# A change to a kernel

A Trainium2 kernel in raw Bass. Each change is traced through the code before it is run; then its result is given, and at the end why.

## The inputs

From the reference program:

~~~python
kernel_name = 'mk_xattn_ffn_d1_seqx_r4_39b0d5'
~~~

The reference program's inputs, by name, type and shape:

~~~text
x: float32 [2, 1024, 256]
ctx_1024: float32 [2, 64, 256]
fside_BxS2_0: float32 [2, 64]
L0_xattn_in_proj_weight: float32 [768, 256]
L0_xattn_in_proj_bias: float32 [768]
L0_xattn_out_proj_weight: float32 [256, 256]
L0_xattn_out_proj_bias: float32 [256]
L0_ffn_gate_w: float32 [8, 256]
L0_ffn_expert_bias: float32 [8]
L0_ffn_w1: float32 [8, 256, 704]
L0_ffn_w2: float32 [8, 704, 256]
L0_ffn_w3: float32 [8, 256, 704]
~~~

## The kernel

This version passes the check below. Parts that the changes do not touch are left out, as marked.

~~~python
from contextlib import ExitStack
import concourse.bass as bass
from concourse import mybir
ALU = mybir.AluOpType
ACT = mybir.ActivationFunctionType
F32 = mybir.dt.float32
F16 = mybir.dt.float16
I32 = mybir.dt.int32
AX = mybir.AxisListType
P = 128
LN_EPS = 1e-5
TINY = 1.2e-38
def xattn_moe(nc, x, ctx_in, abundance, w_in, b_in, w_out, b_out, gate_w, expert_bias, w1, w2, w3, out):
    B, N, D = x.shape
    S2 = ctx_in.shape[1]
    HD = 16
    H = D // HD
    E, _, F = w1.shape
    KD = D // P
    KF = (F + P - 1) // P
    FL = F - (KF - 1) * P
    UT = N // P
    T = B * UT
    TOK = B * N
    SL = H * S2
    HS = SL // 2
    TOPK = 2
    J = (TOK * TOPK + E * (P - 1)) // P
    NOUT = HD + 1
# ... lines 30 to 36 left out
    with ExitStack() as stack:
        def sb(name, shape, dt=F32):
            return stack.enter_context(nc.sbuf_tensor(name, shape, dt))
# ... lines 40 to 59 left out
        take = Region(arena)
        xs = take(T * D).rearrange("p (t d) -> p t d", t=T)
        kb = take(B * SL, F16).rearrange("p (b c n) -> p b c n", b=B, c=H // 2)
        wq_hi, wq_lo = (take(KD * D, F16).rearrange("p (k n) -> p k n", k=KD) for _ in range(2))
        xT = [take(2 * KD * P, F16).rearrange("p (c t) -> p c t", t=P) for _ in range(2)]
        q16 = [take(SL, F16) for _ in range(2)]
        qT = [take(SL, F16).rearrange("p (c t) -> p c t", t=P) for _ in range(2)]
        take = Region(w_hi[:, (E - 1) * WE:E * WE].bitcast(F32))
        prob = [take(SL) for _ in range(2)]
        take = Region(w_lo[:, (E - 1) * WE:E * WE].bitcast(F32))
        probT = [take(SL) for _ in range(2)]
        xn = [sb(f"xn{i}", [P, D]) for i in range(2)]
        xn2 = [sb(f"xn2{i}", [P, D]) for i in range(2)]
        x16 = [sb(f"x16{i}", [P, 2 * D], F16)[:, :] for i in range(2)]
        take = Region(arena)
# ... lines 75 to 79 left out
        take = Region(arena, T * D)
# ... lines 81 to 95 left out
        take = Region(arena)
# ... lines 97 to 104 left out
        y_sb = [xn2[i][:, :] for i in range(2)]
        score_w = sb("score_w", [P, E])
        slot_score = [sb(f"slot_score{i}", [P, 1]) for i in range(2)]
# ... lines 108 to 113 stand in the diff
        before_half = sb("before_half", [P, P], F16)
# ... lines 115 to 120 left out
        gateT = sb("gateT", [P, KD, E])
        woT = sb("woT", [P, KD, D])
# ... lines 123 to 125 left out
        take = Region(w_hi[:, 3 * WE:(E - 1) * WE].bitcast(F32))
        prep = take(6 * D).rearrange("p (r d) -> p r d", r=6)
        wo_n = take(2 * D).rearrange("p (r d) -> p r d", r=2)
        ctx_n = take(D)
        wkT = take(KD * D).rearrange("p (k n) -> p k n", k=KD)
        wvT = take(KD * D).rearrange("p (k n) -> p k n", k=KD)
# ... lines 132 to 138 stand in the diff
        key_share = take(H)
        key_bias = take(H)
        pair_half = take(2)
        bv_row = take(D)[0:1]
        take = Region(w_lo[:, 3 * WE:(E - 1) * WE].bitcast(F32))
# ... lines 144 to 150 left out
        LN_GROUPS = [(0, 2), (2, 4), (4, 8), (8, T)]
# ... lines 152 to 157 left out
        st2 = sb("st2", [P, 6])
        mv2 = sb("mv2", [P, 2])
        rs2 = sb("rs2", [P, 1])
        ve2 = sb("ve2", [P, 1])
        nmr2 = sb("nmr2", [P, 1])
# ... lines 163 to 166 left out
        xn2T = sb("xn2T", [P, KD * P])
        logits = sb("logits", [P, T, E])
        sel16 = sb("sel16", [P, T, E], F16)
        bank = [stack.enter_context(nc.psum_tensor(f"bank{i}", [P, 512], F32)) for i in range(2)]
# ... lines 171 to 183 stand in the diff
            route exp_in exp_out silu_table scores_in selected prefix_ps oneh_ready slots_ps get_ready put_ready experts_ready
# ... lines 185 to 188 left out
        xn2_st = [s["xn2_st0"], s["xn2_st1"]]
        x2_st = [s["x2_st0"], s["x2_st1"]]
# ... lines 191 to 205 stand in the diff
        PIECES = []
# ... lines 207 to 210 left out
        for kind in (0, 1, 0, 1):
# ... lines 212 to 217 stand in the diff
        assert len({p[:3] for p in PIECES}) == len(PIECES) == 4 * E and {p[0] for p in PIECES[LATE:]} == {E - 1}
# ... lines 219 to 225 left out
        def load_piece(queue, n):
            e, g, kind, buf = PIECES[n]
            dst, loaded = stage[kind][buf], w_loads[kind][buf]
            if kind == 0:
                queue.dma_start(dst.rearrange("p (k f) -> p k f", k=KD), (w1, w3)[g][e].rearrange("(k p) f -> p k f", p=P))\
                    .then_inc(loaded, 16)
                return
            c0 = g * KF // 2 * P
            full = KF // 2 - g
            queue.dma_start(dst[:, 0:full * D].rearrange("p (c d) -> p c d", c=full),
                            w2[e][c0:c0 + full * P, :].rearrange("(c p) d -> p c d", p=P)).then_inc(loaded, 16)
            for r in range(2 * g):
                queue.dma_start(dst[r * FL:(r + 1) * FL, full * D:W2H], w2[e][F - FL:F, :]).then_inc(loaded, 16)
# ... lines 239 to 241 left out
        def here(t, lag):
            return 0 <= t - lag < T
# ... lines 244 to 251 left out
        def carry(eng):
# ... lines 253 to 259 stand in the diff
        def _(sp):
            sp.dma_start(ctx_n, ctx_in.rearrange("b s d -> (b s) d")).then_inc(s["ctx_load"], 16)
            w_in_v = w_in.rearrange("(r p) d -> p r d", p=P)
            for b in range(B):
                sp.dma_start(xs[:, b, :], x[b, 0:P, :]).then_inc(s["x_first"], 16)
            sp.dma_start(prep[:, 2:6, :], w_in_v[:, 2:6, :]).then_inc(s["wkv_load"], 16)
            sp.dma_start(prep[:, 0:2, :], w_in_v[:, 0:2, :]).then_inc(s["wq_load"], 16)
# ... lines 267 to 321 stand in the diff
            for b in range(B):
# ... lines 323 to 353 left out
        def _(pool):
# ... lines 355 to 375 left out
                pool.tensor_scalar(ve_all[:, a:b], mv_all[:, a:b, 1], LN_EPS, None, ALU.add).then_inc(s["ln1_ve"], 1)
                pool.wait_ge(s["ln1_ve"], group)
                pool.tensor_tensor(rs_all[:, a:b], ve_all[:, a:b], neg_half[:, a:b], ALU.pow).then_inc(s["ln1_rstd"], 1)
                pool.wait_ge(s["ln1_rstd"], group)
                pool.tensor_tensor(ve_all[:, a:b], mv_all[:, a:b, 0], rs_all[:, a:b], ALU.mult).then_inc(s["ln1_prod"], 1)
                pool.wait_ge(s["ln1_prod"], group)
                pool.tensor_scalar(nmr_all[:, a:b], ve_all[:, a:b], -1.0, None, ALU.mult).then_inc(s["ln1_shift"], 1)
# ... lines 383 to 411 left out
            def weights_low(number, staged, cols):
                pool.wait_ge(s["whi"], number + 1)
                pool.tensor_tensor(w_lo[:, cols], staged[:, :], w_hi[:, cols], ALU.subtract).then_inc(s["wlo"], 1)
            def piece_low(n):
# ... lines 416 to 429 stand in the diff
                    pool.wait_ge(s["ln1_shift"], 4)
                if here(t, 3):
                    bt = t - 3
                    pool.wait_ge(s["ln2_mv"], bt + 1)
                    pool.tensor_scalar(ve2[:, :], mv2[:, 1:2], LN_EPS, None, ALU.add).then_inc(s["ln2_ve"], 1)
# ... lines 435 to 477 left out
            def step(j, par):
# ... lines 479 to 482 left out
                if not static or j >= 2:
# ... lines 484 to 490 left out
                    pool.indirect_dma_start(out=acc[:, :],
                                            out_offset=bass.IndirectOffsetOnAxis(ap=put_now[par][:, 0:1], axis=0),
                                            in_=y_sb[par], in_offset=None, compute_op=ALU.add)\
                        .then_inc(s["put_done"], 16)
            expert_steps(pool, step)
# ... lines 496 to 504 stand in the diff
            act.dma_start(gate_n[:, :], gate_w).then_inc(s["row_loads"], 16)
            act.dma_start(bv_row[:, :], b_in[2 * D:3 * D].rearrange("(a n) -> a n", a=1)).then_inc(s["row_loads"], 16)
            act.dma_start(bo_all[:, :], b_out.rearrange("(a n) -> a n", a=1).broadcast_to([P, D]))\
                .then_inc(s["bo_load"], 16)
            act.dma_start(ebias[:, :], expert_bias.rearrange("(a n) -> a n", a=1).broadcast_to([P, E]))\
                .then_inc(s["eb_load"], 16)
            def piece_high(n):
# ... lines 512 to 577 stand in the diff
                    rows = slice(r * S2, (r + 1) * S2)
                    act.activation(v_blk[rows, b, :, r * NOUT:r * NOUT + HD],
                                   v_bank(b)[rows, :].rearrange("p (j r d) -> p j r d", j=8, r=2)[:, :, r, :], ACT.Identity,
# ... lines 581 to 612 stand in the diff
                    probs_across(t - 1, 0)
                if here(t, 2):
                    bt = t - 2
                    act.wait_ge(s["ot_ps"], bt + 1)
# ... lines 617 to 627 stand in the diff
                    probs_across(t - 1, 1)
                if late_step[t]:
                    act.wait_ge(s["pt_ps"], 2 * T)
                for n in late_step[t]:
                    piece_high(n)
# ... lines 633 to 646 left out
            def step(j, par):
                static = isinstance(j, int)
                if not static or j < J:
# ... lines 650 to 652 left out
                    for c in range(2):
                        act.wait_ge(s["h_ps"], 2 * j + c + 1)
                        act.activation(sil[par].rearrange("p (c n) -> p c n", c=2)[:, c, :], h1_ps[:, c, :], ACT.Silu,
                                       scale=slot_score[par][:, 0:1]).then_inc(s["silu_done"], 1)
# ... lines 657 to 664 left out
        def _(dve):
# ... lines 666 to 670 left out
            def first_stats(tt):
                if tt < B:
                    dve.wait_ge(s["x_first"], 16 * B)
                elif tt < 2 * B:
                    dve.wait_ge(s["x_second"], 16 * B)
                elif tt < 3 * B:
                    dve.wait_ge(s[f"x_load{tt - 2 * B}"], 16)
                dve.bn_stats(st_all[:, tt, :], xs[:, tt, :]).then_inc(s["ln1_stats"], 1)
            def first_moments(a, b):
# ... lines 680 to 685 stand in the diff
            dve.wait_ge(s["cols_ps"], 1)
            dve.tensor_copy(cols3, pt_ps2[:, 0:3]).then_inc(s["cols_sb"], 1)
            dve.wait_ge(s["cols_sb"], 1)
            dve.tensor_scalar(ab_log[:, :], cols3[:, 0:1], TINY, None, ALU.max).then_inc(s["ab_floor"], 1)
            dve.tensor_scalar(ab_mask[:, :], cols3[:, 1:3], 0.0, None, ALU.is_gt).then_inc(s["ab_mask_s"], 1)
            dve.wait_ge(s["ctxT_ps"], 1)
            dve.tensor_copy(ctxT, bk6[:, 0:KD * P]).then_inc(s["ctx_sb"], 1)
            dve.wait_ge(s["consts"], N_CONST_MASK)
            dve.tensor_reduce(pair_half, head_mask.rearrange("p (i r) -> p r i", r=2), AX.X, ALU.add)\
# ... lines 695 to 703 stand in the diff
                dve.tensor_tensor(q16_v[:, :, 1, :], bk7[:, 0:D].rearrange("p (c e) -> p c e", e=2 * HD), q16_v[:, :, 0, :],
# ... lines 705 to 728 stand in the diff
            dve.wait_ge(s["ab_log_s"], 1)
            link(dve.tensor_scalar(key_bias, key_share, ab_log[:, 0:1], None, ALU.add))
            dve.wait_ge(s["consts"], N_CONST_EARLY)
            dve.tensor_copy(bias_v[:, :, :, 0], pairs).then_inc(s["k16_bias"], 1)
            dve.wait_ge(s["k16_hi"], 1)
            dve.scalar_tensor_tensor(out=k16_v[:, :, 2, :], in0=k_row.rearrange("p (c e) -> p c e", e=2 * HD),
                                     scalar=HD ** -0.5, in1=k16_v[:, :, 0, :], op0=ALU.mult, op1=ALU.subtract)\
# ... lines 736 to 756 stand in the diff
                ins.then_inc(s["route"], 1)
                dve.wait_ge(s["route"], n_r[0])
            score, ex, biased, rank_e, pos = r_small
            def gate_shift(a, b):
                dve.wait_ge(s["logit_sb"], b)
# ... lines 762 to 774 left out
            def beaten(a, b):
# ... lines 776 to 778 left out
                rlink(dve.tensor_tensor(rank_w[:, a:b], rank_w[:, a:b], tie[:, None, :, :].broadcast_to(shape),
                                        ALU.is_gt))
            def ranks(a, b):
                rlink(dve.tensor_reduce(rank_e[:, a:b, :], rank_w[:, a:b], AX.X, ALU.add))
                dve.tensor_scalar(sel16[:, a:b, :], rank_e[:, a:b, :], float(TOPK), None, ALU.is_lt)\
# ... lines 784 to 794 stand in the diff
                if here(t, 0):
                    sv = sc_ps[t % 2][:, :].rearrange("p (h n) -> p h n", h=H)
                    if t >= 1:
# ... lines 798 to 803 stand in the diff
                    dve.reciprocal(o_inv[:, :], ov[:, :, HD:NOUT].rearrange("p h n -> p (h n)")).then_inc(s["o_recip"], 1)
# ... lines 805 to 807 left out
                    dve.tensor_tensor(o_sb[:, :].rearrange("p (h n) -> p h n", h=H), ov[:, :, 0:HD],
                                      o_inv[:, :, None].broadcast_to([P, H, HD]), ALU.mult).then_inc(s["o_norm"], 1)
                if here(t, 0):
                    dve.wait_ge(s["smax"], t + 1)
                    if t >= 2:
                        dve.wait_ge(s["pt_ps"], 2 * (t - 1))
# ... lines 814 to 825 stand in the diff
                if t == 1:
                    dve.wait_ge(s["bo_load"], 16)
                    dve.wait_ge(s["consts"], N_CONST_PREP)
# ... lines 829 to 831 left out
                    dve.tensor_copy(bo16[:, :], bo_rest).then_inc(s["bo_s"], 1)
# ... lines 833 to 839 left out
                    dve.tensor_copy(logits[:, bt, :], bk6[:, 0:E]).then_inc(s["logit_sb"], 1)
                if t == T + 1:
                    gate_shift(0, EARLY)
                if here(t, 2):
                    bt = t - 2
                    dve.wait_ge(s["attn_ps"], bt + 1)
                    dve.tensor_tensor(xs[:, bt, :], bk6[:, KD * P:2 * KD * P], xs[:, bt, :], ALU.add).then_inc(s["x2_ready"], 1)
                    dve.wait_ge(s["x2_ready"], bt + 1)
# ... lines 848 to 855 stand in the diff
            gate_scores(EARLY, T, 2)
# ... lines 857 to 922 left out
            def step(j, par):
# ... lines 924 to 936 left out
                if not static or j >= 2:
# ... lines 938 to 940 left out
                    dve.tensor_copy(y_sb[par], bk7[:, 0:D]).then_inc(s["y_ready"], 1)
            expert_steps(dve, step)
        @block.tensor
# ... lines 944 to 957 stand in the diff
                    pe.matmul(bk7[:, 0:D], xT[tt % 2][:, k, :], wq_hi[:, k, :], start=k == 0, stop=False)
                    pe.matmul(bk7[:, 0:D], xT[tt % 2][:, KD + k, :], wq_hi[:, k, :], start=False, stop=False)
                    ins = pe.matmul(bk7[:, 0:D], xT[tt % 2][:, k, :], wq_lo[:, k, :], start=False, stop=k == KD - 1)
                ins.then_inc(s["q_ps"], 1)
            def across(o, parts, ready):
                for k in range(KD):
                    for r in range(2):
                        ins = pe.transpose(o[:, k * D + r * P:k * D + (r + 1) * P], parts[:, r, k * P:(k + 1) * P], idt)
# ... lines 966 to 1021 stand in the diff
                    pe.wait_ge(s["q16_lo"], min(t + 3, T))
                    if bt >= 1:
                        pe.wait_ge(s["o_norm"], bt)
                    for j in range(8):
                        ins = pe.matmul(bk7[:, j * 2 * NOUT:(j + 1) * 2 * NOUT], probT[bt % 2][:, j * P:(j + 1) * P],
                                        v_blk[:, bt % 2, j, :], start=True, stop=True)
                    ins.then_inc(s["o_ps"], 1)
# ... lines 1029 to 1034 stand in the diff
                    ins.then_inc(s["logit_ps"], 1)
                if here(t, 1):
                    pe.wait_ge(s["p_exp"], t)
                    probs_over(t - 1, 0)
                if here(t, 2):
                    bt = t - 2
# ... lines 1041 to 1052 stand in the diff
                    if t == 2:
                        pe.wait_ge(s["bo_s"], 1)
                        pe.wait_ge(s["woT_sb"], 1)
                    o = bk6[:, KD * P:2 * KD * P]
# ... lines 1057 to 1061 left out
            def probs_over(bt, c):
# ... lines 1063 to 1067 left out
                for q in range(4):
                    j = 4 * c + q
                    ins = pe.transpose(pt_ps2[:, j * P:(j + 1) * P], prob[bt % 2][:, j * P:(j + 1) * P], idt)
# ... lines 1071 to 1095 left out
            def step(j, par):
                static = isinstance(j, int)
                if not static or j < J:
# ... lines 1099 to 1101 left out
                    for c in range(2):
                        if not static or j >= 1:
                            pe.wait_ge(s["h_ready"], 2 * j - 1 + c)
                        for ps, half in ((h1_ps, 0), (h3_ps, 1)):
                            for k in range(KD):
# ... lines 1107 to 1109 left out
                                ins = pe.matmul(ps[:, c, :], gT[par][:, k, :], w_lo[:, cols], start=False,
                                                stop=k == KD - 1)
                        ins.then_inc(s["h_ps"], 1)
                if not static or j >= 2:
# ... lines 1114 to 1118 left out
                    for c in range(KF):
# ... lines 1120 to 1124 left out
                        ins = pe.matmul(bk7[:, 0:D], hT[par][:, c, :], w_lo[:, cols], start=False, stop=c == KF - 1)
                    ins.then_inc(s["y_ps"], 1)
            expert_steps(pe, step)
N_CONST = 27
# ... lines 1129 to 1135 stand in the diff
def kernel(**inputs):
# ... lines 1137 to 1151 left out
~~~

## The check

Each version is built for the chip and then run in the instruction-level simulator with its race detector on. The run must end, and the outputs must be finite and agree with the reference within bounds. A version can fail by a data race, a semaphore race, a deadlock, NaN or inf, wrong values, a read of memory that it has not written, or a refusal by the build. The simulator fills memory that was never written with NaN and refuses most reads of bytes that still belong to an earlier tile.

## Change 1, to the kernel above

~~~diff
--- before.py
+++ after.py
@@ -108,6 +108,7 @@
         get_now = [sb(f"get_now{i}", [P, 1], I32) for i in range(2)]
         put_now = [sb(f"put_now{i}", [P, 1], I32) for i in range(2)]
         ident = sb("ident", [P, P])
+        ident16 = sb("ident16", [P, P], F16)
         ones16 = sb("ones16", [P, P], F16)
         shares16 = sb("shares16", [P, P], F16)
         low_rows = sb("low_rows", [P, 1])
@@ -132,7 +133,7 @@
         ctxD = take(KD * B * P).rearrange("p (k b r s) -> p k b r s", k=KD, b=B, r=2)
         ctxT = take(KD * P)
         k_row, k_bias, q_bias, kq_prod = (take(D) for _ in range(4))
-        k16, kT = take(SL, F16), take(SL, F16).rearrange("p (c n) -> p c n", n=P)
+        k16 = take(SL, F16)
         gate_n = take(D)[0:E]
         rows3 = take(P)[0:3]
         cols3 = take(3)
@@ -171,13 +172,16 @@
         sc_ps = [stack.enter_context(nc.psum_tensor(f"sc{i}", [P, 1024], F32)) for i in range(2)]
         pt_ps2 = stack.enter_context(nc.psum_tensor("ptps", [P, 1024], F32))
         bk6, bk7 = bank
+        k_ps = sc_ps[1][:, 0:D]
+        kT_ps = sc_ps[1][:, 512:1024].bitcast(F16).rearrange("p (c n) -> p c n", n=P)
+        qT_ps = [sc_ps[i][:, 512:1024].bitcast(F16).rearrange("p (c n) -> p c n", n=P) for i in range(2)]
         h1_ps = sc_ps[0][:, :].rearrange("p (c n) -> p c n", c=2)[:, :, 0:FH]
         h3_ps = sc_ps[1][:, :].rearrange("p (c n) -> p c n", c=2)[:, :, 0:FH]
         names = """consts ctx_load wkv_load wq_load wo_load row_loads kq_load bo_load eb_load x_first x_second x_load0 x_load1
             w_loads00 w_loads01 w_loads10 w_loads11 xn2_st0 xn2_st1 x2_st0 x2_st1 score_st zero_st
             cols_ps cols_sb ctxT_ps ctx_sb wkT_ps wkT_sb wvT_ps wvT_sb woT_ps woT_sb gT_ps gT_sb wqT_ps wq_hi_s wq_lo_s
-            k_ps k_row_s k16_hi k16_lo k16_bias kt_in kb_dve v_ps v_sb ab_floor ab_mask_s ab_log_s prep_dve bo_s
-            ln1_stats ln1_mv ln1_ve ln1_rstd ln1_prod ln1_shift xn_first xn_ready xh_hi xh_lo xt_in0 xt_in1 q_ps q16_hi q16_lo
+            k_ps k_row_s k16_hi k16_lo k16_bias kt_ps kb_dve qt_ps qt_sb v_ps v_sb ab_floor ab_mask_s ab_log_s prep_dve bo_s
+            ln1_stats ln1_mv ln1_ve ln1_rstd ln1_prod ln1_shift xn_first xn_ready ident16_s rows_load xt_ps xt_hi xt_lo q_ps q16_hi q16_lo
             qt_in0 qt_in1 s_ps smax ssub p_exp pt_ps pt_sb
             o_ps o_recip o_norm ot_ps ot_sb attn_ps x2_ready ln2_stats ln2_mv ln2_ve ln2_rstd ln2_shift xn2_ready
             x2t_ps x2t_sb logit_ps logit_sb whi wlo
@@ -191,15 +195,16 @@
         gathered = [s["gat0"], s["gat1"]]
         gt_in = [s["gt_in0"], s["gt_in1"]]
         ht_in = [s["ht_in0"], s["ht_in1"]]
-        xt_in = [s["xt_in0"], s["xt_in1"]]
         qt_in = [s["qt_in0"], s["qt_in1"]]
         def landed(j, par):
             return 16 * ((j - par) // 2 + 1) if isinstance(j, int) else 8 * (j - par) + 16
         def loads_of(tt):
             return 16 * (tt // 2 + 1)
+        def queries_landed(tt):
+            return 16 * (tt // 2)
         STEPS = T + 4
         FIRST_X = LN_GROUPS[1][1]
-        plan = [[0], [1, 0], [0, 1]] + [[0], [1, 1], [0]] * 4 + [[0], [1, 1]] + [[]] * 3
+        plan = [[], []] + [[0], [0, 1], [0], [1, 0], [1, 1]] * 3 + [[]] * 3
         late = [[]] * T + [[0], [0], [1], [1]]
         halves = [iter([(e, g) for e in range(E) for g in range(2)]) for _ in range(2)]
         placed = [0, 0]
@@ -212,6 +217,7 @@
             add_piece(kind)
         AHEAD = len(PIECES)
         at_step = [[add_piece(kind) for kind in kinds] for kinds in plan]
+        at_step[0:2] = [0, 1], [2, 3]
         LATE = len(PIECES)
         late_step = [[add_piece(kind) for kind in kinds] for kinds in late]
         assert len(at_step) == len(late_step) == STEPS
@@ -253,7 +259,7 @@
             names = {nc.vector.engine: "carried_dve", nc.gpsimd.engine: "carried_pool", nc.sync.engine: "carried_sp"}
             eng.sem_inc(s[names[eng.engine]], 1)
         def v_bank(b):
-            return sc_ps[1][:, 0:D] if b == 0 else pt_ps2[:, 512:512 + D]
+            return pt_ps2[:, b * 512:b * 512 + D]
         assert J % 2 == 1
         block = stack.enter_context(nc.Block())
         @block.sync
@@ -267,55 +273,37 @@
             for b in range(B):
                 sp.dma_start(xs[:, B + b, :], x[b, P:2 * P, :]).then_inc(s["x_second"], 16)
             sp.dma_start(wo_n, w_out.rearrange("(r p) d -> p r d", p=P)).then_inc(s["wo_load"], 16)
-            def tokens_across(tt):
-                sp.wait_ge(s["xh_lo"], tt + 1)
-                if tt >= 2:
-                    sp.wait_ge(s["q_ps"], tt - 1)
-                sp.dma_start_transpose(xT[tt % 2], x16[tt % 2]).then_inc(xt_in[tt % 2], 16)
             def queries_across(tt):
                 sp.wait_ge(s["q16_hi"], tt + 1)
                 sp.wait_ge(s["q16_lo"], tt + 1)
-                if tt >= 2:
-                    sp.wait_ge(s["s_ps"], tt - 1)
+                sp.wait_ge(s["s_ps"], tt - 1)
                 sp.dma_start_transpose(qT[tt % 2], q16[tt % 2]).then_inc(qt_in[tt % 2], 16)
             def load(n):
                 if rank(n)[0]:
                     sp.wait_ge(s["whi"], rank(n)[1] + 1)
                     sp.wait_ge(s["wlo"], rank(n)[1] + 1)
                 load_piece(sp, n)
-            sp.wait_ge(s["consts"], N_CONST_EARLY)
-            tokens_across(0)
-            tokens_across(1)
-            sp.wait_ge(s["k16_hi"], 1)
-            sp.wait_ge(s["k16_lo"], 1)
-            sp.wait_ge(s["k16_bias"], 2)
-            sp.dma_start_transpose(kT, k16).then_inc(s["kt_in"], 16)
-            queries_across(0)
-            tokens_across(2)
-            queries_across(1)
-            tokens_across(3)
+            for b in range(B):
+                sp.dma_start(xs[:, 2 * B + b:T:2, :], x[b, 2 * P:N, :].rearrange("(u p) d -> p u d", p=P))\
+                    .then_inc(s[f"x_load{b}"], 16)
+            for n in range(AHEAD):
+                load(n)
             sp.wait_ge(s["consts"], N_CONST_PREP)
             sp.dma_start(acc[TOK:TOK + P, :], zero_rows).then_inc(s["zero_st"], 16)
-            for n in at_step[0]:
-                load(n)
             def step(t):
                 if here(t, -2):
                     queries_across(t + 2)
-                if t == 0:
-                    tokens_across(4)
                 if here(t, 3):
                     bt = t - 3
                     sp.wait_ge(s["xn2_ready"], bt + 1)
                     sp.dma_start(table_v[bt % 2, bt // 2, :, 0:D], xn2[bt % 2][:, :]).then_inc(xn2_st[bt % 2], 16)
-                if t + 1 < STEPS:
-                    for n in at_step[t + 1] + late_step[t + 1]:
-                        load(n)
                 if here(t, 2):
                     bt = t - 2
                     sp.wait_ge(s["x2_ready"], bt + 1)
                     sp.dma_start(acc_v[bt % 2, bt // 2], xs[:, bt, :]).then_inc(x2_st[bt % 2], 16)
-                if here(t, -5):
-                    tokens_across(t + 5)
+                if t + 2 < STEPS:
+                    for n in at_step[t + 2] + late_step[t + 2]:
+                        load(n)
             for t in range(STEPS):
                 step(t)
             sp.wait_ge(s["scores_in"], 2)
@@ -416,14 +404,12 @@
                 kind, buf = PIECES[n][2:]
                 weights_low(n, stage[kind][buf], piece_columns(n))
             def rows_apply(tt):
-                pool.wait_ge(s["xh_lo"], tt - 1)
+                pool.wait_ge(s["xt_ps"], tt - 1)
                 pool.tensor_scalar(xn[tt % 2][:, :], xs[:, tt, :], rs_all[:, tt:tt + 1], nmr_all[:, tt:tt + 1], ALU.mult,
                                    ALU.add).then_inc(s["xn_ready"], 1)
             first_scales(*LN_GROUPS[2], 3)
             pool.wait_ge(s["ln1_shift"], 3)
             rows_apply(4)
-            for n in range(AHEAD):
-                piece_low(n)
             def step(t):
                 if t == 2:
                     first_scales(*LN_GROUPS[3], 4)
@@ -496,9 +482,9 @@
         @block.scalar
         def _(act):
             act.dma_start(rows3[0:1, :], abundance.rearrange("b s -> (b s)").rearrange("(a n) -> a n", a=1))\
-                .then_inc(s["row_loads"], 16)
+                .then_inc(s["rows_load"], 16)
             for r in range(2):
-                act.dma_start(rows3[1:3, r * S2:(r + 1) * S2], abundance).then_inc(s["row_loads"], 16)
+                act.dma_start(rows3[1:3, r * S2:(r + 1) * S2], abundance).then_inc(s["rows_load"], 16)
             for i, row in enumerate((q_bias, k_bias)):
                 act.dma_start(row, b_in[i * D:(i + 1) * D].rearrange("(a n) -> a n", a=1).broadcast_to([P, D]))\
                     .then_inc(s["kq_load"], 16)
@@ -512,66 +498,51 @@
                 e, g, kind, buf = PIECES[n]
                 act.wait_ge(w_loads[kind][buf], loads_landed(n))
                 act.activation(w_hi[:, piece_columns(n)], stage[kind][buf][:, :], ACT.Copy).then_inc(s["whi"], 1)
-            def load_rest_of_x(b):
-                act.dma_start(xs[:, 2 * B + b:T:2, :], x[b, 2 * P:N, :].rearrange("(u p) d -> p u d", p=P))\
-                    .then_inc(s[f"x_load{b}"], 16)
             act.wait_ge(s["ab_floor"], 1)
             act.activation(ab_log[:, :], ab_log[:, :], ACT.Ln).then_inc(s["ab_log_s"], 1)
             act.activation(oT[:, 0:1], ident[:, 0:1], ACT.Exp)
             def rows_apply(tt):
                 act.wait_ge(s["ln1_shift"], tt // 2 + 1)
                 if tt >= 2:
-                    act.wait_ge(s["xh_lo"], tt - 1)
+                    act.wait_ge(s["xt_ps"], tt - 1)
                 act.activation(xn[tt % 2][:, :], xs[:, tt, :], ACT.Identity, bias=nmr_all[:, tt:tt + 1],
                                scale=rs_all[:, tt:tt + 1]).then_inc(s["xn_first"], 1)
             def tokens_high(tt):
-                if tt < FIRST_X:
-                    act.wait_ge(s["xn_first"], tt + 1)
-                else:
-                    act.wait_ge(s["xn_ready"], tt + 1 - FIRST_X)
+                act.wait_ge(s["xt_ps"], tt + 1)
                 if tt >= 2:
-                    act.wait_ge(xt_in[tt % 2], loads_of(tt - 2))
-                act.activation(x16[tt % 2][:, 0:D], xn[tt % 2][:, :], ACT.Copy).then_inc(s["xh_hi"], 1)
+                    act.wait_ge(s["q_ps"], tt - 1)
+                act.activation(xT[tt % 2][:, 0:KD, :], bk6[:, 0:KD * P].rearrange("p (c t) -> p c t", t=P), ACT.Copy)\
+                    .then_inc(s["xt_hi"], 1)
             def queries_high(tt):
                 act.wait_ge(s["q_ps"], tt + 1)
                 if tt >= 2:
-                    act.wait_ge(qt_in[tt % 2], loads_of(tt - 2))
+                    act.wait_ge(s["qt_ps"], tt - 1) if tt < 4 else act.wait_ge(qt_in[tt % 2], queries_landed(tt - 2))
                 act.activation(q16[tt % 2].rearrange("p (c q e) -> p c q e", q=4, e=2 * HD)[:, :, 0:3:2, :],
                                bk7[:, 0:D].rearrange("p (c e) -> p c e", e=2 * HD)[:, :, None, :]
                                .broadcast_to([P, H // 2, 2, 2 * HD]), ACT.Copy).then_inc(s["q16_hi"], 1)
-            for tt in range(B):
-                rows_apply(tt)
-                tokens_high(tt)
+            def queries_evict(tt):
+                act.wait_ge(s["qt_ps"], tt + 1)
+                act.activation(qT[tt % 2], qT_ps[tt % 2], ACT.Copy).then_inc(s["qt_sb"], 1)
+            rows_apply(0)
             act.wait_ge(s["wkT_ps"], 1)
             act.activation(wkT, sc_ps[0][:, 0:KD * D].rearrange("p (k n) -> p k n", k=KD), ACT.Copy).then_inc(s["wkT_sb"], 1)
-            load_rest_of_x(0)
+            tokens_high(0)
             act.wait_ge(s["wqT_ps"], 1)
             act.activation(wq_hi, sc_ps[0][:, 512:512 + KD * D].rearrange("p (k n) -> p k n", k=KD), ACT.Copy)\
                 .then_inc(s["wq_hi_s"], 1)
+            rows_apply(1)
             act.wait_ge(s["k_row_s"], 1)
             act.wait_ge(s["consts"], N_CONST_EARLY)
             act.activation(k16.rearrange("p (c q e) -> p c q e", q=4, e=2 * HD)[:, :, 0:2, :],
                            k_row.rearrange("p (c e) -> p c e", e=2 * HD)[:, :, None, :]
                            .broadcast_to([P, H // 2, 2, 2 * HD]), ACT.Copy, scale=HD ** -0.5).then_inc(s["k16_hi"], 1)
-            load_rest_of_x(1)
-            load_piece(act, 0)
-            load_piece(act, 1)
+            queries_high(0)
+            tokens_high(1)
             rows_apply(2)
-            tokens_high(2)
-            queries_high(0)
-            act.wait_ge(s["wvT_ps"], 1)
-            act.activation(wvT, sc_ps[0][:, 0:KD * D].rearrange("p (k n) -> p k n", k=KD), ACT.Copy)\
-                .then_inc(s["wvT_sb"], 1)
+            queries_evict(0)
+            queries_high(1)
             rows_apply(3)
-            queries_high(1)
-            load_piece(act, 2)
-            act.wait_ge(s["woT_ps"], 1)
-            act.activation(woT[:, :, :], pt_ps2[:, 0:2 * D].rearrange("p (k n) -> p k n", k=2), ACT.Copy)\
-                .then_inc(s["woT_sb"], 1)
-            tokens_high(3)
-            load_piece(act, 3)
-            piece_high(0)
-            for b in range(B):
+            def values_evict(b):
                 act.wait_ge(s["v_ps"], b + 1)
                 act.wait_ge(s["ab_mask_s"], 1)
                 for r in range(2):
@@ -581,32 +552,37 @@
                                    scale=ab_mask[rows, b:b + 1]).then_inc(s["v_sb"], 1)
                     act.activation(v_blk[rows, b, :, r * NOUT + HD:(r + 1) * NOUT],
                                    ab_mask[rows, b:b + 1, None].broadcast_to([S2, 8, 1]), ACT.Copy).then_inc(s["v_sb"], 1)
-            piece_high(1)
-            tokens_high(4)
+            def first_step():
+                tokens_high(2)
+                queries_evict(1)
+                act.wait_ge(s["wvT_ps"], 1)
+                act.activation(wvT, pt_ps2[:, 0:KD * D].rearrange("p (k n) -> p k n", k=KD), ACT.Copy)\
+                    .then_inc(s["wvT_sb"], 1)
+                queries_high(2)
+                tokens_high(3)
+                act.wait_ge(s["woT_ps"], 1)
+                act.activation(woT[:, :, :], pt_ps2[:, 512:512 + 2 * D].rearrange("p (k n) -> p k n", k=2), ACT.Copy)\
+                    .then_inc(s["woT_sb"], 1)
+                queries_high(3)
+                for b in range(B):
+                    values_evict(b)
             def step(t):
                 if t == T + 2:
                     act.wait_ge(s["exp_in"], 1)
                     act.activation(r_small[1][:, 0:EARLY, :], r_small[1][:, 0:EARLY, :], ACT.Exp).then_inc(s["exp_out"], 1)
-                if here(t, 1):
-                    act.wait_ge(s["ssub"], t)
-                    act.activation(prob[(t - 1) % 2], prob[(t - 1) % 2], ACT.Exp).then_inc(s["p_exp"], 1)
                 if t == 0:
-                    for n in range(2, AHEAD):
-                        piece_high(n)
+                    first_step()
                 if here(t, 4):
                     bt = t - 4
                     act.wait_ge(s["x2t_ps"], bt + 1)
                     if bt >= 1:
                         act.wait_ge(s["logit_ps"], bt)
-                    act.activation(xn2T[:, :], bk6[:, 0:KD * P], ACT.Copy).then_inc(s["x2t_sb"], 1)
-                if here(t, 3):
-                    bt = t - 3
-                    act.wait_ge(s["ln2_shift"], bt + 1)
-                    if bt >= 2:
-                        act.wait_ge(xn2_st[bt % 2], loads_of(bt - 2))
-                        act.wait_ge(s["x2t_ps"], bt - 1)
-                    act.activation(xn2[bt % 2][:, :], xs[:, bt, :], ACT.Identity, bias=nmr2[:, 0:1], scale=rs2[:, 0:1])\
-                        .then_inc(s["xn2_ready"], 1)
+                    act.activation(xn2T[:, :], pt_ps2[:, 0:KD * P], ACT.Copy).then_inc(s["x2t_sb"], 1)
+                if t >= 1 and here(t, -4):
+                    tokens_high(t + 4)
+                if here(t, 1):
+                    act.wait_ge(s["ssub"], t)
+                    act.activation(prob[(t - 1) % 2], prob[(t - 1) % 2], ACT.Exp).then_inc(s["p_exp"], 1)
                 for n in at_step[t][0:1]:
                     piece_high(n)
                 if here(t, 1):
@@ -617,11 +593,18 @@
                     if bt >= 1:
                         act.wait_ge(s["attn_ps"], bt)
                     act.activation(oT[:, :], bk6[:, KD * P:2 * KD * P], ACT.Copy).then_inc(s["ot_sb"], 1)
-                for tt in (2, 3) if t == 0 else (t + 3,):
-                    if tt < T:
-                        queries_high(tt)
-                if here(t, -5):
-                    tokens_high(t + 5)
+                if t >= 1 and here(t, -3):
+                    queries_high(t + 3)
+                if t == 1:
+                    tokens_high(5)
+                if here(t, 3):
+                    bt = t - 3
+                    act.wait_ge(s["ln2_shift"], bt + 1)
+                    if bt >= 2:
+                        act.wait_ge(xn2_st[bt % 2], loads_of(bt - 2))
+                        act.wait_ge(s["x2t_ps"], bt - 1)
+                    act.activation(xn2[bt % 2][:, :], xs[:, bt, :], ACT.Identity, bias=nmr2[:, 0:1], scale=rs2[:, 0:1])\
+                        .then_inc(s["xn2_ready"], 1)
                 for n in at_step[t][1:]:
                     piece_high(n)
                 if here(t, 1):
@@ -680,6 +663,8 @@
                 dve.wait_ge(s["ln1_stats"], b)
                 for tt in range(a, b):
                     dve.bn_aggr(mv_all[:, tt, :], st_all[:, tt, :]).then_inc(s["ln1_mv"], 1)
+            dve.wait_ge(s["consts"], 2)
+            dve.tensor_copy(ident16[:, :], ident[:, :]).then_inc(s["ident16_s"], 1)
             for tt in range(*LN_GROUPS[0]):
                 first_stats(tt)
             first_moments(*LN_GROUPS[0])
@@ -695,9 +680,9 @@
                 .then_inc(s["prep_dve"], 1)
             n_d[0] += 1
             def tokens_low(tt):
-                dve.wait_ge(s["xh_hi"], tt + 1)
-                dve.tensor_tensor(x16[tt % 2][:, D:2 * D], xn[tt % 2][:, :], x16[tt % 2][:, 0:D], ALU.subtract)\
-                    .then_inc(s["xh_lo"], 1)
+                dve.wait_ge(s["xt_hi"], tt + 1)
+                dve.tensor_tensor(xT[tt % 2][:, KD:2 * KD, :], bk6[:, 0:KD * P].rearrange("p (c t) -> p c t", t=P),
+                                  xT[tt % 2][:, 0:KD, :], ALU.subtract).then_inc(s["xt_lo"], 1)
             def queries_low(tt):
                 dve.wait_ge(s["q16_hi"], tt + 1)
                 q16_v = q16[tt % 2].rearrange("p (c q e) -> p c q e", q=4, e=2 * HD)
@@ -705,24 +690,18 @@
                                   ALU.subtract).then_inc(s["q16_lo"], 1)
             def spread_keys(b):
                 for r in range(2):
-                    dve.tensor_scalar(kb[:, b, :, r * S2:(r + 1) * S2], kT[:, :, b * S2:(b + 1) * S2], pair_half[:, r:r + 1],
+                    dve.tensor_scalar(kb[:, b, :, r * S2:(r + 1) * S2], kT_ps[:, :, b * S2:(b + 1) * S2], pair_half[:, r:r + 1],
                                       None, ALU.mult).then_inc(s["kb_dve"], 1)
             tokens_low(0)
-            tokens_low(1)
-            for tt in range(*LN_GROUPS[1]):
-                first_stats(tt)
-            first_moments(*LN_GROUPS[1])
-            dve.wait_ge(s["ctx_sb"], 1)
-            for k in range(KD):
-                dve.tensor_copy(ctxD[:, k],
-                                ctxT[:, k * P:(k + 1) * P].rearrange("p (b s) -> p b s", b=B)[:, :, None, :]
-                                .broadcast_to([P, B, 2, S2])).then_inc(s["ctx_sb"], 1)
+            dve.wait_ge(s["wq_hi_s"], 1)
+            dve.tensor_tensor(wq_lo, sc_ps[0][:, 512:512 + KD * D].rearrange("p (k n) -> p k n", k=KD), wq_hi, ALU.subtract)\
+                .then_inc(s["wq_lo_s"], 1)
             k16_v = k16.rearrange("p (c q e) -> p c q e", q=4, e=2 * HD)
             bias_v = k16.rearrange("p (c q r e) -> p c q r e", q=4, r=2, e=HD)[:, :, 3, :, :]
             pairs = key_bias.rearrange("p (c r) -> p c r", r=2)
             dve.wait_ge(s["k_ps"], 1)
             dve.wait_ge(s["kq_load"], 32)
-            dve.tensor_tensor(k_row, sc_ps[1][:, 0:D], k_bias, ALU.add).then_inc(s["k_row_s"], 1)
+            dve.tensor_tensor(k_row, k_ps, k_bias, ALU.add).then_inc(s["k_row_s"], 1)
             dve.wait_ge(s["k_row_s"], 1)
             link(dve.scalar_tensor_tensor(out=kq_prod, in0=k_row, scalar=HD ** -0.5, in1=q_bias, op0=ALU.mult, op1=ALU.mult))
             link(dve.tensor_reduce(key_share, kq_prod.rearrange("p (h e) -> p h e", e=HD), AX.X, ALU.add))
@@ -736,21 +715,22 @@
                 .then_inc(s["k16_lo"], 1)
             dve.wait_ge(s["k16_bias"], 1)
             dve.tensor_tensor(bias_v[:, :, :, 1], pairs, bias_v[:, :, :, 0], ALU.subtract).then_inc(s["k16_bias"], 1)
-            dve.wait_ge(s["wq_hi_s"], 1)
-            dve.tensor_tensor(wq_lo, sc_ps[0][:, 512:512 + KD * D].rearrange("p (k n) -> p k n", k=KD), wq_hi, ALU.subtract)\
-                .then_inc(s["wq_lo_s"], 1)
+            queries_low(0)
+            for tt in range(*LN_GROUPS[1]):
+                first_stats(tt)
+            first_moments(*LN_GROUPS[1])
+            dve.wait_ge(s["kt_ps"], 1)
+            spread_keys(0)
+            tokens_low(1)
             dve.wait_ge(s["gT_ps"], 1)
-            dve.tensor_copy(gateT[:, :, :], bk7[:, 0:KD * E].rearrange("p (k e) -> p k e", k=KD)).then_inc(s["gT_sb"], 1)
-            tokens_low(2)
-            queries_low(0)
-            for tt in range(*LN_GROUPS[2]):
-                first_stats(tt)
-            first_moments(*LN_GROUPS[2])
+            dve.tensor_copy(gateT[:, :, :], pt_ps2[:, 512:512 + KD * E].rearrange("p (k e) -> p k e", k=KD)).then_inc(s["gT_sb"], 1)
             queries_low(1)
-            dve.wait_ge(s["kt_in"], 16)
-            spread_keys(0)
-            tokens_low(3)
             spread_keys(1)
+            dve.wait_ge(s["ctx_sb"], 1)
+            for k in range(KD):
+                dve.tensor_copy(ctxD[:, k],
+                                ctxT[:, k * P:(k + 1) * P].rearrange("p (b s) -> p b s", b=B)[:, :, None, :]
+                                .broadcast_to([P, B, 2, S2])).then_inc(s["ctx_sb"], 1)
             n_r = [0]
             def rlink(ins):
                 n_r[0] += 1
@@ -784,11 +764,6 @@
                     .then_inc(s["selected"], 1)
             def step(t):
                 ov = bk7[:, 0:H * NOUT].rearrange("p (h n) -> p h n", h=H)
-                if here(t, 3):
-                    dve.wait_ge(s["ln2_stats"], t - 2)
-                    if t >= 4:
-                        dve.wait_ge(s["ln2_shift"], t - 3)
-                    dve.bn_aggr(mv2[:, :], st2[:, :]).then_inc(s["ln2_mv"], 1)
                 if t == T + 2:
                     gate_scores(0, EARLY, 1)
                     beaten(0, EARLY)
@@ -798,6 +773,10 @@
                         dve.wait_ge(s["ssub"], t)
                     dve.wait_ge(s["s_ps"], t + 1)
                     dve.tensor_reduce(top[:, :], sv, AX.X, ALU.max).then_inc(s["smax"], 1)
+                if t == 0:
+                    tokens_low(2)
+                elif here(t, -4):
+                    tokens_low(t + 4)
                 if here(t, 2):
                     bt = t - 2
                     dve.wait_ge(s["o_ps"], bt + 1)
@@ -814,12 +793,17 @@
                     dve.tensor_tensor(prob[t % 2].rearrange("p (h n) -> p h n", h=H), sv,
                                       top[:, :, None].broadcast_to([P, H, S2]), ALU.subtract).then_inc(s["ssub"], 1)
                 if t == 0:
-                    tokens_low(4)
-                for tt in (2, 3) if t == 0 else (t + 3,):
-                    if tt < T:
-                        queries_low(tt)
-                if t in (0, 1):
-                    for n in range(8 + 4 * t, 12 + 4 * t):
+                    queries_low(2)
+                    tokens_low(3)
+                    queries_low(3)
+                    for n in range(*LN_GROUPS[2]):
+                        first_stats(n)
+                    first_moments(*LN_GROUPS[2])
+                elif here(t, -3):
+                    queries_low(t + 3)
+                if t == 1:
+                    tokens_low(5)
+                    for n in range(*LN_GROUPS[3]):
                         first_stats(n)
                 if t == 1:
                     first_moments(*LN_GROUPS[3])
@@ -848,8 +832,10 @@
                     if bt >= 1:
                         dve.wait_ge(s["ln2_mv"], bt)
                     dve.bn_stats(st2[:, :], xs[:, bt, :]).then_inc(s["ln2_stats"], 1)
-                if here(t, -5):
-                    tokens_low(t + 5)
+                    dve.wait_ge(s["ln2_stats"], bt + 1)
+                    if bt >= 1:
+                        dve.wait_ge(s["ln2_shift"], bt)
+                    dve.bn_aggr(mv2[:, :], st2[:, :]).then_inc(s["ln2_mv"], 1)
             for t in range(STEPS):
                 step(t)
             gate_shift(EARLY, T)
@@ -944,14 +930,33 @@
         def _(pe):
             pe.wait_ge(s["consts"], 2)
             idt = ident[:, :]
-            pe.wait_ge(s["row_loads"], 16 * ROW_DMAS)
-            pe.transpose(pt_ps2[:, 0:3], rows3, ident[0:3, 0:3]).then_inc(s["cols_ps"], 1)
             pe.wait_ge(s["ctx_load"], 16)
             for k in range(KD):
                 ins = pe.transpose(bk6[:, k * P:(k + 1) * P], ctx_n[:, k * P:(k + 1) * P], idt)
             ins.then_inc(s["ctxT_ps"], 1)
+            pe.wait_ge(s["rows_load"], 16 * 3)
+            pe.transpose(pt_ps2[:, 0:3], rows3, ident[0:3, 0:3]).then_inc(s["cols_ps"], 1)
+            def x_transpose(tt):
+                if tt < FIRST_X:
+                    pe.wait_ge(s["xn_first"], tt + 1)
+                else:
+                    pe.wait_ge(s["xn_ready"], tt + 1 - FIRST_X)
+                if tt >= 1:
+                    pe.wait_ge(s["xt_lo"], tt)
+                else:
+                    pe.wait_ge(s["ctx_sb"], 1)
+                for k in range(KD):
+                    ins = pe.transpose(bk6[:, k * P:(k + 1) * P], xn[tt % 2][:, k * P:(k + 1) * P], idt)
+                ins.then_inc(s["xt_ps"], 1)
+            def queries_over(tt):
+                pe.wait_ge(s["ident16_s"], 1)
+                pe.wait_ge(s["q16_hi"], tt + 1)
+                pe.wait_ge(s["q16_lo"], tt + 1)
+                for c in range(H // 2):
+                    ins = pe.transpose(qT_ps[tt % 2][:, c, :], q16[tt % 2][:, c * P:(c + 1) * P], ident16[:, :])
+                ins.then_inc(s["qt_ps"], 1)
             def queries(tt):
-                pe.wait_ge(xt_in[tt % 2], loads_of(tt))
+                pe.wait_ge(s["xt_lo"], tt + 1)
                 if tt >= 1:
                     pe.wait_ge(s["q16_lo"], tt)
                 for k in range(KD):
@@ -966,56 +971,80 @@
                 ins.then_inc(s[ready], 1)
             pe.wait_ge(s["wkv_load"], 16)
             across(sc_ps[0], prep[:, 2:4, :], "wkT_ps")
+            x_transpose(0)
             pe.wait_ge(s["wq_load"], 16)
             across(sc_ps[0][:, 512:1024], prep[:, 0:2, :], "wqT_ps")
-            for k in range(KD):
-                ins = pe.transpose(bk7[:, k * E:(k + 1) * E], gate_n[:, k * P:(k + 1) * P], ident[0:E, 0:E])
-            ins.then_inc(s["gT_ps"], 1)
-            pe.wait_ge(s["ctx_sb"], 1)
             pe.wait_ge(s["wkT_sb"], 1)
             for k in range(KD):
-                ins = pe.matmul(sc_ps[1][:, 0:D], ctxT[:, k * P:(k + 1) * P], wkT[:, k, :], start=k == 0, stop=k == KD - 1)
+                ins = pe.matmul(k_ps, ctxT[:, k * P:(k + 1) * P], wkT[:, k, :], start=k == 0, stop=k == KD - 1)
             ins.then_inc(s["k_ps"], 1)
-            across(sc_ps[0], prep[:, 4:6, :], "wvT_ps")
-            pe.wait_ge(s["wo_load"], 16)
-            pe.wait_ge(s["cols_sb"], 1)
-            across(pt_ps2, wo_n, "woT_ps")
+            x_transpose(1)
+            pe.wait_ge(s["wq_lo_s"], 1)
+            queries(0)
+            pe.wait_ge(s["ident16_s"], 1)
+            pe.wait_ge(s["k16_hi"], 1)
+            pe.wait_ge(s["k16_lo"], 1)
+            pe.wait_ge(s["k16_bias"], 2)
+            for c in range(H // 2):
+                ins = pe.transpose(kT_ps[:, c, :], k16[:, c * P:(c + 1) * P], ident16[:, :])
+            ins.then_inc(s["kt_ps"], 1)
+            queries_over(0)
+            pe.wait_ge(s["row_loads"], 16 * ROW_DMAS)
+            for k in range(KD):
+                ins = pe.transpose(pt_ps2[:, 512 + k * E:512 + (k + 1) * E], gate_n[:, k * P:(k + 1) * P], ident[0:E, 0:E])
+            ins.then_inc(s["gT_ps"], 1)
+            queries(1)
             def values(b):
                 for k in range(KD):
                     pe.matmul(v_bank(b), ctxD[:, k, b].rearrange("p r s -> p (r s)"), wvT[:, k, :], start=k == 0,
                               stop=False)
                 pe.matmul(v_bank(b), ones_row[:, :], bv_row[:, :], start=False, stop=True).then_inc(s["v_ps"], 1)
-            pe.wait_ge(s["wq_lo_s"], 1)
-            pe.wait_ge(s["gT_sb"], 1)
-            queries(0)
-            pe.wait_ge(s["wvT_sb"], 1)
-            pe.wait_ge(s["k_row_s"], 1)
-            pe.wait_ge(s["ctx_sb"], 1 + KD)
-            pe.wait_ge(s["consts"], N_CONST_PREP)
-            values(0)
-            queries(1)
-            values(1)
+            def first_step():
+                x_transpose(2)
+                pe.wait_ge(s["kb_dve"], 4)
+                queries_over(1)
+                pe.wait_ge(s["cols_sb"], 1)
+                across(pt_ps2, prep[:, 4:6, :], "wvT_ps")
+                queries(2)
+                x_transpose(3)
+                pe.wait_ge(s["wo_load"], 16)
+                pe.wait_ge(s["gT_sb"], 1)
+                across(pt_ps2[:, 512:1024], wo_n, "woT_ps")
+                pe.wait_ge(s["wvT_sb"], 1)
+                pe.wait_ge(s["ctx_sb"], 1 + KD)
+                pe.wait_ge(s["consts"], N_CONST_PREP)
+                values(0)
+                queries(3)
+                pe.wait_ge(s["woT_sb"], 1)
+                values(1)
             def step(t):
                 if here(t, 0):
-                    pe.wait_ge(qt_in[t % 2], loads_of(t))
-                    pe.wait_ge(s["kb_dve"], min(2 * t + 2, 4))
                     if t >= 2:
+                        pe.wait_ge(qt_in[t % 2], queries_landed(t))
                         pe.wait_ge(s["ssub"], t - 1)
-                    elif t == 1:
-                        pe.wait_ge(s["v_sb"], 4)
+                    else:
+                        pe.wait_ge(s["qt_sb"], t + 1)
+                        pe.wait_ge(s["kb_dve"], 2 * t + 2)
                     for c in range(H // 2):
                         ins = pe.matmul(sc_ps[t % 2][:, c * P:(c + 1) * P], qT[t % 2][:, c, :], kb[:, t % 2, c, :],
                                         start=True, stop=True)
                     ins.then_inc(s["s_ps"], 1)
+                if t == 0:
+                    first_step()
+                    return
                 if here(t, 4):
                     bt = t - 4
                     pe.wait_ge(s["xn2_ready"], bt + 1)
-                    pe.wait_ge(s["x2_ready"], min(t - 2, T))
-                    if bt >= 1:
-                        pe.wait_ge(s["logit_sb"], bt)
+                    pe.wait_ge(s["pt_sb"], 2 * min(t - 1, T))
                     for k in range(KD):
-                        ins = pe.transpose(bk6[:, k * P:(k + 1) * P], xn2[bt % 2][:, k * P:(k + 1) * P], idt)
+                        ins = pe.transpose(pt_ps2[:, k * P:(k + 1) * P], xn2[bt % 2][:, k * P:(k + 1) * P], idt)
                     ins.then_inc(s["x2t_ps"], 1)
+                if here(t, -4):
+                    if t >= 3:
+                        pe.wait_ge(s["x2_ready"], t - 2)
+                    if t >= 5:
+                        pe.wait_ge(s["logit_sb"], t - 4)
+                    x_transpose(t + 4)
                 if here(t, 2):
                     bt = t - 2
                     pe.wait_ge(s["pt_sb"], 2 * (bt + 1))
@@ -1029,6 +1058,11 @@
                 if here(t, 4):
                     bt = t - 4
                     pe.wait_ge(s["x2t_sb"], bt + 1)
+                    if here(t, -4):
+                        pe.wait_ge(s["xt_lo"], t + 5)
+                    if bt >= 1:
+                        pe.wait_ge(s["logit_sb"], bt)
+                    pe.wait_ge(s["x2_ready"], min(t - 2, T))
                     for k in range(KD):
                         ins = pe.matmul(bk6[:, 0:E], xn2T[:, k * P:(k + 1) * P], gateT[:, k, :],
                                         start=k == 0, stop=k == KD - 1)
@@ -1041,12 +1075,15 @@
                     pe.wait_ge(s["o_norm"], bt + 1)
                     if bt >= 1:
                         pe.wait_ge(s["x2_ready"], bt)
+                    if here(t, -4):
+                        pe.wait_ge(s["xt_lo"], t + 5)
                     for k in range(KD):
                         ins = pe.transpose(bk6[:, (KD + k) * P:(KD + k + 1) * P], o_sb[:, k * P:(k + 1) * P], idt)
                     ins.then_inc(s["ot_ps"], 1)
-                for tt in (2, 3) if t == 0 else (t + 3,):
-                    if tt < T:
-                        queries(tt)
+                if here(t, -3):
+                    queries(t + 3)
+                if t == 1:
+                    x_transpose(5)
                 if here(t, 2):
                     bt = t - 2
                     pe.wait_ge(s["ot_sb"], bt + 1)
@@ -1129,7 +1166,7 @@
 N_CONST_MASK = 6
 N_CONST_EARLY = 9
 N_CONST_PREP = 18
-ROW_DMAS = 5
+ROW_DMAS = 2
 _INS = ["x", "ctx_1024", "fside_BxS2_0", "L0_xattn_in_proj_weight", "L0_xattn_in_proj_bias",
         "L0_xattn_out_proj_weight", "L0_xattn_out_proj_bias", "L0_ffn_gate_w", "L0_ffn_expert_bias",
         "L0_ffn_w1", "L0_ffn_w2", "L0_ffn_w3"]
~~~

### Trace

**Step 1. The diff, hunk by hunk.**
- `ident16` is added. `kT` in SBUF goes.
- `k_ps`, `kT_ps` and `qT_ps` become views of `sc_ps`. Semaphores `xt_ps`, `xt_hi`, `xt_lo`, `kt_ps`, `qt_ps`, `qt_sb`, `rows_load` and `ident16_s` replace `xt_in*`, `xh_*` and `kt_in`.
- `queries_landed` is added, `plan` is rewritten, and `at_step[0:2]` takes pieces 0 to 3. `v_bank` moves to the two banks of `pt_ps2`.
- SP: token and key transposes go; the rest of x and the AHEAD loads move here.
- Pool: `rows_apply` waits on `xt_ps`; the AHEAD `piece_low` loop goes.
- ACT: `tokens_high` reads `bk6` and writes `xT`; `queries_evict`, `values_evict` and `first_step` are new, and the step order changes.
- DVE: `tokens_low` reads `bk6`; keys are spread from `kT_ps`; stats and `bn_aggr` move.
- PE: `x_transpose`, `queries_over` and `first_step` are new; x2t goes to `pt_ps2`. `ROW_DMAS` is 2.

**Step 2. Sizes and the plan.** The stats that ran as `range(8 + 4 * t, 12 + 4 * t)` for t = 0, 1 end at 16, and the new code covers the same tiles with `LN_GROUPS[3] = (8, T)`, so T = 16 and STEPS = 20. The plan has 2 + 15 + 3 = 20 entries. Each group of five holds four 0s and four 1s, so three groups give 12 and 12. With 2 and 2 ahead and 2 and 2 late that is 32, the same total as the old plan. The list assertions hold.

**Step 3. Prologue banks.** Does `qT_ps[1]` overwrite `kT_ps` while DVE reads it? Both are `sc_ps[1][:, 512:1024]`, 2 KiB, which is 8 × 128 f16. `queries_over(1)` follows `pe.wait_ge(s["kb_dve"], 4)`, after all four spreads. `qT_ps[0]` reuses the wqT bank, and `pe.wait_ge(s["wq_lo_s"], 1)` comes before it. `wvT` into `pt_ps2` bank 0 waits on `cols_sb`; `woT` into bank 1 waits on `gT_sb`; the two `values` wait on `wvT_sb` and `woT_sb`. These are ordered.

**Step 4. Removed wait `v_sb` at t == 1.** Can `probs_over(0, 0)` overwrite `pt_ps2` before the values leave? PE waits on `p_exp` >= 1, whose Exp sits in ACT step 1, behind both `values_evict` calls of `first_step`. The Trainium skill's tensor engine page gives ACT as strict FIFO, so the evictions come first.

**Step 5. q16 and qT reuse.** `queries_high(2)` waits on `qt_ps` >= 1 and `queries_high(3)` on >= 2, the transposes that read those buffers. For tt = 4 the wait is `queries_landed(2)` = 16, which is the DMA transpose of tile 2. Scores at t = 2 wait for 16 too. The counts agree.

**Step 6. Prologue liveness for x tiles.** `x_transpose(tt)` waits on `xt_lo` >= tt; `tokens_high(tt)` waits on `xt_ps` >= tt+1; `tokens_low(tt)` waits on `xt_hi` >= tt+1.
- Tile 0: the PE transpose follows `ctx_sb`; `xt_ps`, `xt_hi` and `xt_lo` reach 1.
- Tile 1: PE goes after k_ps, ACT after `queries_high(0)`, DVE after `spread_keys(0)`. `kt_ps` comes from PE before `queries(1)`, so all three reach 2.
- Tile 2: PE `first_step` transposes; ACT `first_step` opens with `tokens_high(2)`; DVE step 0 calls `tokens_low(2)` after `s_ps` >= 1, which precedes `first_step` on PE. They reach 3.
- Tile 3: PE after `queries(2)`, ACT after `queries_high(2)`, DVE after `queries_low(2)`. They reach 4.

`queries(3)` then has `xt_lo` >= 4, and `values(1)` has `woT_sb`. Step 0 ends on every engine with the three counters at 4.

**Step 7. Who handles tile 4?** PE step 0 ends in `first_step()` and `return`, so its `here(t, -4)` block does not run at t = 0. `first_step` names only `x_transpose(2)` and `x_transpose(3)`. ACT `first_step` names only `tokens_high(2)` and `(3)`, and its step call is guarded by `t >= 1 and here(t, -4)`. DVE at t = 0 takes `tokens_low(2)` instead of the `elif`, then `tokens_low(3)`. `here(t, lag)` is `0 <= t - lag < T`, so at t = 1 the argument is t + 4 = 5. No printed call names tile 4. Could a left-out line do it? `x_transpose` is a new name, so unchanged lines that built and passed before cannot call it.

**Step 8. Step 1 by hand.** PE issues scores(1), which needs `qt_sb` >= 2 and `kb_dve` >= 4; both hold. Then `here(1, -4)` gives `x_transpose(5)`:
- `xn_ready` >= 5 + 1 - 4 = 2 needs pool `rows_apply(5)`, which itself waits on `xt_ps` >= 4; that can be met, though the pool's step call is left out.
- `pe.wait_ge(s["xt_lo"], tt)` needs 5. `xt_lo` stands at 4.

The next increment of `xt_lo` is DVE step 1's `tokens_low(5)`, waiting on `xt_hi` >= 6 (value 4). ACT step 1's first relevant call is `tokens_high(5)`, waiting on `xt_ps` >= 6 (value 4), and only PE raises `xt_ps`, behind its stuck wait. PE waits for DVE, DVE for ACT, ACT for PE.

**Step 9. Could something else raise `xt_lo`?** It is incremented only in `tokens_low`, a DVE function. DVE calls up to that point are tiles 0, 1, 2 and 3. The second `tokens_low(5)`, under `if t == 1`, lies behind the first on the same queue. The cycle does not depend on timing.

**Step 10. Remaining places.** x2t in `pt_ps2` waits on `pt_sb` >= 2·min(t−1, T), and the later `probs_over` follows the `x2t_sb` wait. In `bk6`, `x_transpose(6)` at t = 2 would wait on `xt_lo` 6; at t = 3 it waits on `x2_ready` 1, the bt = 0 add. These are ordered but never reached. `ROW_DMAS` = 2 matches gate and bv, and `rows_load` is 48 for three DMAs. The f16 transposes have f16 inputs and outputs at even, dense positions.

**Step 11. Weighing.** The prologue and step 0 show no unordered access in the printed lines. In step 1 all three engines ask for tile 5 when four tiles have been counted, so `xt_lo` stays one short on every schedule. The forecast is a deadlock at step 1, with PE at `xt_lo` >= 5, ACT at `xt_ps` >= 6 and DVE at `xt_hi` >= 6. A race reported earlier from left-out lines is the main alternative.

Verdict before the run: it deadlocks (chance of passing: 3 in 100).

### Result

The version deadlocked.

~~~text
DeadlockException: Deadlock detected!
simulate(): machine quiescent with 28 timeline(s) still parked — deadlock:
  core 0 I-1010: parked on SemWait { wait: SyncWait { sync_type: semaphore, id: 164, ant_name: Some("xt_ps"), wait_mode: sem_ge_imm, wait_value: Some(6), wait_reg: None }, receive_overhead_ns: 4 }
  core 0 I-1639: parked on SemWait { wait: SyncWait { sync_type: semaphore, id: 165, ant_name: Some("xt_hi"), wait_mode: sem_ge_imm, wait_value: Some(6), wait_reg: None }, receive_overhead_ns: 7 }
  core 0 I-2517: parked on SemWait { wait: SyncWait { sync_type: semaphore, id: 166, ant_name: Some("xt_lo"), wait_mode: sem_ge_imm, wait_value: Some(5), wait_reg: None }, receive_overhead_ns: 29 }
[cut]
~~~

## Trying a fix

Steps 7 to 9 found this: tile 4 is skipped. The message's `xt_ps` 6 and `xt_hi` 6 belong to tile 5 in `tokens_high` and `tokens_low`, `xt_lo` 5 to `x_transpose(5)`. The first slot at t = 1 must take tile 4, before `queries(4)`.

~~~diff
--- before.py
+++ after.py
@@ -580,5 +580,5 @@
                     act.activation(xn2T[:, :], pt_ps2[:, 0:KD * P], ACT.Copy).then_inc(s["x2t_sb"], 1)
                 if t >= 1 and here(t, -4):
-                    tokens_high(t + 4)
+                    tokens_high(t + 4 if t >= 2 else 4)
                 if here(t, 1):
                     act.wait_ge(s["ssub"], t)
@@ -777,5 +777,5 @@
                     tokens_low(2)
                 elif here(t, -4):
-                    tokens_low(t + 4)
+                    tokens_low(t + 4 if t >= 2 else 4)
                 if here(t, 2):
                     bt = t - 2
@@ -1045,5 +1045,5 @@
                     if t >= 5:
                         pe.wait_ge(s["logit_sb"], t - 4)
-                    x_transpose(t + 4)
+                    x_transpose(t + 4 if t >= 2 else 4)
                 if here(t, 2):
                     bt = t - 2
~~~

Tile 4 raises all three counters to 5, which `queries(4)` needs; the existing t = 1 calls then take tile 5, and t = 2 takes tile 6. Each tile occurs once, and the `xT` reuse waits agree. Steps from 1 on have not run to the end before: a race on `bk6` or `pt_ps2`, or an unsuited left-out Pool or load line, may have been hidden. The printed waits look consistent, so a pass is likelier than not. Chance of passing: 72 in 100.

The patched version passed the check.

The pass confirms that tile 4 was the only missing tile and bears out both the cause and the forecast; the patched version was not run on a chip. The patch cures the fault: it adds no wait and keeps the whole change. The three edited calls were tested together, not singly.

## Why change 1 failed

The deciding rule comes from the code: a wait for a count that no reachable increment supplies never ends. A chip would hang as well, because the hang-debugging page of the Trainium skill names unsatisfiable semaphore waits as a cause. Before the change, explicit calls `tokens_across(4)`, `tokens_high(4)` and `tokens_low(4)` ahead of the tile 5 calls protected these lines.

The trace in hindsight. The forecast of a deadlock at step 1 was right, and steps 7 and 8 decided it. One sentence of step 7 is too wide: "No printed call names tile 4" holds for `x_transpose`, `tokens_high` and `tokens_low`, but Pool calls `rows_apply(4)` and `queries(t + 3)` is tile 4 at t = 1. The conclusion stands. The recounts hold: T = 16, 32 pieces, and counters at 4 after step 0. Step 8 noted that the pool's step call is left out; the message shows PE parked on `xt_lo`, so its earlier `xn_ready` wait was met. Step 11's doubt about an earlier race is settled by the run. The later `bk6` and `pt_ps2` ordering of step 10 was not reached by the failing run; the patched version ran through it without a report, which proves nothing for a chip. The trace named no second fault.

To carry over. When a software pipeline's prologue or lead distance changes, list the tile index that each engine handles at the prologue, t = 0, t = 1 and t = 2, and check that no index is skipped or repeated, since a count-based wait for `tt + 1` assumes every earlier tile was counted.
